# A change to a kernel

A Trainium2 kernel in raw Bass. Each change is traced through the code before it is run; then its result is given, and at the end why.

## The inputs

The reference program's inputs, by name, type and shape:

~~~text
x: float32 [16, 128, 128]
ctx_1024: float32 [16, 128, 128]
g_xattn: float32 [2]
g_ffn: float32 [2]
L0_xattn_w_q: float32 [128, 128]
L0_xattn_b_q: float32 [128]
L0_xattn_w_k: float32 [128, 128]
L0_xattn_b_k: float32 [128]
L0_xattn_w_v: float32 [128, 128]
L0_xattn_b_v: float32 [128]
L0_xattn_w_o: float32 [128, 128]
L0_xattn_b_o: float32 [128]
L0_ffn_gate_w: float32 [128, 64]
L0_ffn_shared_gate_w: float32 [128, 1]
L0_ffn_shared_gate_up_w: float32 [128, 512]
L0_ffn_shared_down_w: float32 [256, 128]
L0_ffn_expert_gate_up_w: float32 [64, 128, 128]
L0_ffn_expert_down_w: float32 [64, 64, 128]
L1_xattn_Wq: float32 [128, 128]
L1_xattn_bq: float32 [128]
L1_xattn_Wk: float32 [128, 128]
L1_xattn_bk: float32 [128]
L1_xattn_Wv: float32 [128, 128]
L1_xattn_bv: float32 [128]
L1_xattn_Wo: float32 [128, 128]
L1_xattn_bo: float32 [128]
L1_ffn_W: float32 [128, 128]
L1_ffn_b: float32 [128]
L1_ffn_V_r: float32 [128, 32]
L1_ffn_C: float32 [128, 32]
~~~

## The kernel

This version passes the check below. Parts that the changes do not touch are left out, as marked.

~~~python
from contextlib import ExitStack
import numpy as np
import concourse.bass as bass
from concourse import mybir
F32 = mybir.dt.float32
F16 = mybir.dt.float16
BF16 = mybir.dt.bfloat16
I32 = mybir.dt.int32
I16 = mybir.dt.int16
ALU = mybir.AluOpType
ACT = mybir.ActivationFunctionType
AXX = mybir.AxisListType.X
P = 128
NB = 16
D = 128
# ... lines 16 to 44 left out
def program(nc, x, ctx, consts, wqkvo, bcol, brow, gates, gate_w, sgu, sdown, egu, edown,
            ffn_wt, ffn_vt, ffn_ct, out):
    with ExitStack() as es:
        def sb(name, shape, dt=F32):
            return es.enter_context(nc.sbuf_tensor(name, shape, dt))
        def sem(name):
            return es.enter_context(nc.semaphore(name))
# ... lines 52 to 58 left out
        NBO = 3 * D
        BIG = sb("BIG", [P, 8192])
        BR = BIG[:, 0:NBO]
        BR_rest = BIG[:, NBO:2 * NBO]
        BR_part = BIG[:, 2 * NBO:3 * NBO].bitcast(BF16).rearrange("p (k n) -> p k n", k=2)
        B3 = sb("B3", [P, NBO], BF16)
# ... lines 65 to 73 left out
        CXB = sb("CXB", [P, 2, D])
        XN = sb("XN", [P, 2, D])
        XC = sb("XC", [P, 2, 2 * D])
        HL = sb("HL", [P, 2, 2, P], F16)
        SEL = sb("SEL", [P, 2, 2, G, P], F16)
        QS = sb("QS", [P, 512], F16)
        STORE_A = sb("STORE_A", [P, 2048])
        STORE_B = sb("STORE_B", [P, 2048])
        QM = STORE_A[:, :].bitcast(F16).rearrange("p (b g j q) -> p b g j q", b=2, g=G, j=J)
        KS = sb("KS", [P, 2, G, P], F16)
        VM = sb("VM", [P, 2, G, D])
        VM_p = VM[:, :, :, :].rearrange("p b g d -> p b (g d)")
        VM_blocks = [bass.AP(v.tensor, v.offset, [v.ap[0], [32, J], [D + DH, G], [1, DH]]) for v in (VM_p[:, 0, :], VM_p[:, 1, :])]
        NM = sb("NM", [P, G, J], BF16)
        E = STORE_B[:, :].rearrange("p (g n) -> p g n", g=G)
        RD = sb("RD", [P, D])
        CN = sb("CN", [P, 2, D])
        STATS = sb("STATS", [P, 2, 6])
        MV = sb("MV", [P, NB, 2])
        MV_now = sb("MV_now", [P, 2])
        RS3 = sb("RS3", [P, NB, 1])
        RS = RS3[:, :, 0]
        VE = sb("VE", [P, NB])
        TB = sb("TB", [P, NB, ROW])
        XNT = sb("XNT", [P, T])
        GW = sb("GW", [P, EXPERTS + 1])
        SGU = sb("SGU", [P, 2 * FS])
        SD = sb("SD", [P, 2, D])
        EGU = sb("EGU", [P, EXPERTS, 2 * FE])
        ED = sb("ED", [P, EXPERTS // 2, D])
        ROUTE = sb("ROUTE", [P, 4, NB, EXPERTS])
        LG = ROUTE[:, 0, :, :]
        LM = sb("LM", [P, NB, EXPERTS])
        MASK = sb("MASK", [P, NB, EXPERTS], BF16)
        POS = ROUTE[:, 1, :, :]
        COUNT = ROUTE[:, 2, :, :]
        SLOT3 = ROUTE[:, 3, :, :].rearrange("p n e -> p (n e)").bitcast(I16).rearrange("p (w n e) -> p w n e", w=2, n=NB)
        SLOT, HI = SLOT3[:, 0, :, :], SLOT3[:, 1, :, :]
        LOW = sb("LOW", [P, NB, EXPERTS], I16)
        TOP = sb("TOP", [P, NB, 8])
        SUMS = sb("SUMS", [P, NB])
        SG = sb("SG", [P, NB])
        HOT = BIG[:, :].bitcast(F16).rearrange("p (w n g s e) -> p w n g s e", w=2, n=NB, g=NG, s=DIG)
        GA = BIG[:, :].rearrange("p (c r) -> p c r", r=ROW)
        IDX = sb("IDX", [P, NG, DIG, EG])
        IDF = sb("IDF", [P, CH])
        IDI = sb("IDI", [P, CH], I32)
        OWNP = sb("OWNP", [P, DIG, 2, EG])
        WD = sb("WD", [P, CH, 2])
        DST = sb("DST", [P, CH], I32)
        XG = STORE_A[:, :].rearrange("p (b s n) -> p b s n", b=2, s=DIG)
        TG = sb("TG", [P, 512])
        H1 = sb("H1", [P, 512])
        AH = sb("AH", [P, EG // 2, 2, CAP])
        YT = sb("YT", [P, DIG, DIG, EG // 2, 2])
        YS = ROUTE[:, :, :, :].rearrange("p a n e -> p (a n e)").rearrange("p (c d) -> p c d", d=D)
        TS_ = STORE_B[:, 0:1024].rearrange("p (c n) -> p c n", c=2)
        HS = STORE_B[:, 1024:2048].rearrange("p (c n) -> p c n", c=2)
        SH = sb("SH", [P, 4, D])
        PART = YS[:, 0:2 * TOPK, :].rearrange("p (b k) d -> p b (k d)", b=2)
        HALF = H1[:, :]
        QUARTER = TG[:, 0:256]
        YSUM = sb("YSUM", [P, 2, D])
        STATS_T = sb("STATS_T", [P, 2, 6])
        MV_T = sb("MV_T", [P, 2, 2])
        VAR_T = sb("VAR_T", [P, 2, 1])
        RS_T = sb("RS_T", [P, 2, 1])
        minus_half = sb("minus_half", [P, NB])
        FIRST = sb("FIRST", [1, 1])
        NTOP = sb("NTOP", [P, NB])
        TOPX = sb("TOPX", [P, NB, TOPK])
        ZERO = PART[:, 0, :]
        WF = sb("WF", [P, D])
        FWT = sb("FWT", [P, D])
        FVC = sb("FVC", [32, 2, D])
        zrow = sb("zrow", [1, ROW])
        OT = EGU[:, 0:8, :].rearrange("p (b n) d -> p b n d", b=2)
        ld_con, ld_w, ld_b, ld_moe, ld_ffn = (sem(n) for n in ("ld_con", "ld_w", "ld_b", "ld_moe", "ld_ffn"))
        ld_shared = sem("ld_shared")
        ld_x = [sem(f"ld_x{m}") for m in range(4)]
# ... lines 154 to 160 stand in the diff
        qs_mm, q_stacked = sem("qs_mm"), sem("q_stacked")
        q_masked, q_masked3 = sem("q_masked"), sem("q_masked3")
        ks_mm, k_stacked = sem("ks_mm"), sem("k_stacked")
        v_mm, v_done = sem("v_mm"), sem("v_done")
        recip_done, ctx_done, o_mm, x_done, stat_done, mv_done = (
            sem(n) for n in ("recip_done", "ctx_done", "o_mm", "x_done", "stat_done", "mv_done"))
        aggr_done, funcs_set = sem("aggr_done"), sem("funcs_set")
        zero_set, zero_st = sem("zero_set"), sem("zero_st")
        e_var, e_rs, e_xn, e_tr, e_xt = (sem(n) for n in ("e_var", "e_rs", "e_xn", "e_tr", "e_xt"))
        m_lg, m_lgc, m_top, m_exp, m_step, m_mask, m_less, m_inv = (
            sem(n) for n in ("m_lg", "m_lgc", "m_top", "m_exp", "m_step", "m_mask", "m_less", "m_inv"))
        m_scan, m_w, m_dest, m_raw, m_slot = sem("m_scan"), sem("m_w"), sem("m_dest"), sem("m_raw"), sem("m_slot")
        m_pos, m_hot, m_ids, m_idx = sem("m_pos"), sem("m_hot"), sem("m_ids"), sem("m_idx")
        m_tab, m_tabw = sem("m_tab"), sem("m_tabw")
        g_in = [sem(f"g_in{g}") for g in range(NG)]
        g_tr, g_xt, g_up, g_tanh, g_h1, g_act, g_dn, g_yt, g_bk, g_ys, g_wd, g_own = (
            sem(n) for n in ("g_tr", "g_xt", "g_up", "g_tanh", "g_h1", "g_act", "g_dn", "g_yt", "g_bk", "g_ys", "g_wd", "g_own"))
        y_st = sem("y_st")
        h_mm, h_tanh, h_h1, h_act, h_dn, h_sh, h_x = (sem(n) for n in ("h_mm", "h_tanh", "h_h1", "h_act", "h_dn", "h_sh", "h_x"))
        p_in = [sem("p_in0"), sem("p_in1")]
        p_first, p_step, p_sum, p_x, p_stat, p_aggr, p_var, p_rs = (
            sem(n) for n in ("p_first", "p_step", "p_sum", "p_x", "p_stat", "p_aggr", "p_var", "p_rs"))
        f_mm, f_x = sem("f_mm"), sem("f_x")
        f_st = [sem("f_st0"), sem("f_st1")]
        x_v = x.rearrange("(n p) d -> p n d", p=P)
        ctx_v = ctx.rearrange("(n p) d -> n p d", p=P)
        out_v = out.rearrange("(m n p) d -> m p n d", p=P, n=4)
        parts_z = parts.rearrange("(b a r) d -> b a (r d)", b=NB, a=P)
        egu_v = egu.rearrange("(b e) h f -> b h e f", b=NB)
        edown_v = edown.rearrange("(b k u) i h -> b (u i) k h", b=NB, u=2)
        parts_v = parts.rearrange("(n p k) d -> n p (k d)", p=P, k=TOPK)
        def wait(eng, semaphore, value):
            if isinstance(value, int) and value <= 0:
                return
            eng.wait_ge(semaphore, value)
        def over_batches(eng, layer, step, peeled=1):
            def pair(i, last):
                for p in range(2):
                    step(i, p, NB * layer + 2 * i + p, last)
            pair(0, False)
            with eng.Fori(1, NB // 2 - peeled) as i:
                pair(i, False)
            for i in range(NB // 2 - peeled, NB // 2):
                pair(i, i == NB // 2 - 1)
        block = es.enter_context(nc.Block())
        @block.sync
        def _(sp):
            sp.dma_start(X[:, 0:4, :], x_v[:, 0:4, :]).then_inc(ld_x[0], 16)
            sp.dma_start(CON[:, :], consts).then_inc(ld_con, 16)
            def ctx_tile(i, p, B, last):
                wait(sp, tr_mm, B - 1)
                b = i * 2 + p
                sp.dma_start(CXB[:, p, :], ctx_v[b, :, :]).then_inc(cx_in[p], 16)
            for p in range(2):
                ctx_tile(0, p, p, False)
            for m in range(1, 4):
                sp.dma_start(X[:, 4 * m:4 * m + 4, :], x_v[:, 4 * m:4 * m + 4, :]).then_inc(ld_x[m], 16)
            sp.dma_start(GW[:, :], gate_w).then_inc(ld_shared, 16)
            sp.dma_start(SGU[:, :], sgu).then_inc(ld_shared, 16)
            sp.dma_start(SD[:, :, :], sdown.rearrange("(c p) d -> p c d", p=P)).then_inc(ld_shared, 16)
            sp.wait_ge(zero_set, 2)
            sp.dma_start(table[0:1, :], zrow[:, :]).then_inc(zero_st, 16)
            def later_loads(b):
                ne, nk = EXPERTS // NB, EXPERTS // 2 // NB
                sp.dma_start(EGU[:, bass.ds(b * ne, ne), :], egu_v[b, :, :, :]).then_inc(ld_moe, 16)
                sp.dma_start(ED[:, bass.ds(b * nk, nk), :], edown_v[b, :, :, :]).then_inc(ld_moe, 16)
                sp.dma_start(parts_z[b, :, :], ZERO).then_inc(zero_st, 16)
            for b in range(2):
                later_loads(b)
            with sp.Fori(1, NB // 2) as i:
                for p in range(2):
                    ctx_tile(i, p, i * 2 + p, False)
                    later_loads(i * 2 + p)
            rows_v = table[1:T + 1, :].rearrange("(n p) r -> p n r", p=P)
            sp.wait_ge(e_xn, 4)
            sp.dma_start(rows_v[:, :, 0:D], TB[:, :, 0:D]).then_inc(m_tabw, 16)
            sp.wait_ge(m_w, 1)
            sp.wait_ge(m_dest, 1)
            sp.dma_start(rows_v[:, :, D:ROW], TB[:, :, D:ROW]).then_inc(m_tabw, 16)
            for p in range(2):
                ctx_tile(0, p, NB + p, False)
            sp.wait_ge(y_st, 16 * CH)
            def parts_tile(i, p, n):
                if isinstance(n, int):
                    wait(sp, p_first, n - 1)
                else:
                    wait(sp, p_step, 2 * n - 7)
                sp.dma_start(PART[:, p, :], parts_v[i * 2 + p, :, :]).then_inc(p_in[p], 16)
            for p in range(2):
                parts_tile(0, p, p)
            for p in range(2):
                parts_tile(1, p, 2 + p)
                ctx_tile(1, p, NB + 2 + p, False)
            with sp.Fori(2, NB // 2) as i:
                for p in range(2):
                    parts_tile(i, p, i * 2 + p)
                    ctx_tile(i, p, i * 2 + (NB + p), False)
            for m in range(4):
                sp.wait_ge(f_x, m + 1)
                sp.dma_start(out_v[m], OT[:, m % 2, :, :]).then_inc(f_st[m % 2], 16)
            for s in f_st:
                sp.wait_ge(s, 32)
        @block.gpsimd
        def _(pool):
            def rsqrt_of_variances(turn, lo, hi):
                pool.wait_ge(e_var, turn)
                pool.tensor_tensor(RS[:, lo:hi], VE[:, lo:hi], minus_half[:, lo:hi], ALU.pow).then_inc(e_rs, 1)
            pool.memset(ones_b[:, :], 1.0).then_inc(const_set, 1)
            pool.memset(minus_half[:, :], -0.5).then_inc(p_rs, 1)
            pool.memset(SEL[:, :, :, :, :], 0.0).then_inc(sel_zero, 1)
            pool.memset(VM[:, :, :, :], 0.0).then_inc(vm_zero, 1)
            pool.wait_ge(p_rs, 1)
            rsqrt_of_variances(1, 0, 4)
            pool.memset(ones_d[:, :, :], 0.0).then_inc(const_set, 1)
            pool.wait_ge(const_set, 2)
            for g in range(G):
                pool.memset(ones_d[:, g, g * DH:(g + 1) * DH], 1.0).then_inc(const_set, 1)
            pool.memset(B3[:, :], 0.0).then_inc(const_set, 1)
            pool.memset(zrow[:, :], float(T * TOPK)).then_inc(const_set, 1)
            pool.memset(AH[:, :, :, :], 0.0).then_inc(const_set, 1)
# ... lines 281 to 286 stand in the diff
            pool.wait_ge(m_scan, 1)
            pool.tensor_tensor(TB[:, :, D + EXPERTS:ROW], COUNT[:, :, :],
                               CON[:, C_TOK8:C_TOK8 + NB].rearrange("p (n o) -> p n o", o=1).to_broadcast([P, NB, EXPERTS]),
                               ALU.add).then_inc(m_dest, 1)
            pool.wait_ge(m_exp, 4)
            pool.wait_ge(m_inv, 1)
            pool.tensor_tensor(TB[:, :, D:D + EXPERTS], LM[:, :, :],
                               SUMS[:, :].rearrange("p (n o) -> p n o", o=1).to_broadcast([P, NB, EXPERTS]),
                               ALU.mult).then_inc(m_w, 1)
            pool.wait_ge(zero_st, 16 * (NB + 1))
            pool.wait_ge(m_tabw, 32)
            for g in range(NG):
                pool.wait_ge(m_idx, 1)
                for s in range(DIG):
                    c = g * DIG + s
                    pool.indirect_dma_start(GA[:, c, :], None, table[:, :],
                                            bass.IndirectOffsetOnAxis(ap=IDI[:, c:c + 1], axis=0)).then_inc(g_in[g], 16)
            for g in range(NG):
                pool.wait_ge(g_wd, g + 1)
                for s in range(DIG):
                    c = g * DIG + s
                    pool.wait_ge(g_ys, 2 * g + s // 4 + 1)
                    pool.indirect_dma_start(parts[:, :], bass.IndirectOffsetOnAxis(ap=DST[:, c:c + 1], axis=0),
                                            YS[:, c, :], None, bounds_check=T * TOPK - 1,
                                            oob_is_err=False).then_inc(y_st, 16)
            def tile_sum(i, p, n):
                pool.wait_ge(p_in[p], i * 16 + 16)
                wait(pool, p_sum, n - 2)
                pool.tensor_tensor(HALF[:, :], PART[:, p, 0:512], PART[:, p, 512:1024], ALU.add).then_inc(p_step, 1)
                pool.wait_ge(p_step, n * 2 - 3)
                pool.tensor_tensor(QUARTER[:, :], HALF[:, 0:256], HALF[:, 256:512], ALU.add).then_inc(p_step, 1)
                pool.wait_ge(p_step, n * 2 - 2)
                wait(pool, p_x, n - 1)
                pool.tensor_tensor(YSUM[:, p, :], QUARTER[:, 0:128], QUARTER[:, 128:256], ALU.add).then_inc(p_sum, 1)
            def tile_rsqrt(p, n):
                pool.wait_ge(p_var, n + 1)
                wait(pool, xn_done, n + (NB - 1))
                pool.tensor_tensor(RS_T[:, p, :], VAR_T[:, p, :], minus_half[:, 0:1], ALU.pow).then_inc(p_rs, 1)
            for p in range(2):
                tile_rsqrt(p, p)
                tile_sum(1, p, 2 + p)
            with pool.Fori(2, NB // 2) as i:
                for p in range(2):
                    tile_rsqrt(p, i * 2 + (p - 2))
                    tile_sum(i, p, i * 2 + p)
            for p in range(2):
                tile_rsqrt(p, NB - 2 + p)
            rsqrt_of_variances(5, 0, 12)
            rsqrt_of_variances(6, 12, NB)
        @block.tensor
        def _(pe):
            def output_biases():
                pe.wait_ge(ld_w, 16)
                pe.wait_ge(ld_ffn, 48)
                for layer in range(2):
                    pe.matmul(bank[6][:, layer * D:(layer + 1) * D], BC[:, layer, 2:3].to_broadcast([P, P]),
                              W[:, layer, 3, :], start=True, stop=True)
                pe.matmul(bank[6][:, 2 * D:3 * D], FVC[:, 0, :], FVC[:, 1, :], start=True, stop=True).then_inc(bias_mm, 1)
            def transposes(layer, i, p, B, o=7):
                wait(pe, xn_done, B + 1)
                pe.wait_ge(cx_in[p], i * 16 + (NB // 2 * layer + 1) * 16)
                if o == 7:
                    wait(pe, split_done, B)
                    wait(pe, x_done, B - 3)
                pe.transpose(bank[o][:, 0:D], XN[:, p, :], ident)
                pe.transpose(bank[o][:, D:2 * D], CXB[:, p, :], ident).then_inc(tr_mm, 1)
            def v_project(layer, p, B, o=7):
                pe.matmul(bank[o][:, 0:D], XC[:, p, D:2 * D], W[:, layer, 2, :], start=True, stop=True).then_inc(v_mm, 1)
            def qk_project(layer, p, B, o=7):
                wait(pe, xc_done, B + 1)
                for which in range(2):
                    mm = pe.matmul(bank[o][:, (1 + which) * D:(2 + which) * D], W[:, layer, which, :],
                                   XC[:, p, which * D:(which + 1) * D], start=True, stop=True)
                mm.then_inc(qk_mm, 1)
            def stack(which, done, o=4):
                for g in range(G):
                    for part in range(2):
                        mm = pe.matmul(bank[o][:, g * P:(g + 1) * P], SEL[:, which, part, g, :], HL[:, which, part, :],
                                       start=(part == 0), stop=(part == 1))
                mm.then_inc(done, 1)
# ... lines 367 to 405 left out
            def o_project(layer, p, B, read, value):
# ... lines 407 to 410 left out
                pe.matmul(bank[7][:, 0:D], ones_b[:, :], B3[:, off:off + D], start=False, stop=True).then_inc(o_mm, 1)
# ... lines 412 to 425 left out
            def last_products(m):
                pe.wait_ge(e_xt, 4 + m + 1)
                for n in range(4):
# ... lines 429 to 431 left out
                    mm = pe.matmul(bank[m][:, n * P:(n + 1) * P], ones_b[:, :], B3[:, 2 * D:NBO],
# ... lines 433 to 435 left out
            def attention(layer):
# ... lines 437 to 453 left out
                if layer == 0:
                    pe.wait_ge(const_set, 9)
# ... lines 456 to 460 left out
                def step(i, p, B, last):
                    q = 1 - p
                    end = last and p == 1
                    first = isinstance(i, int) and i == 0 and p == 0
                    for g in range(G):
                        if layer == 0 and isinstance(i, int) and B == 1 and g == 1:
                            pe.wait_ge(bias_set, 2)
                        if g < 2:
                            max_pass(p, g + 2, B)
                        elif not end:
# ... lines 471 to 473 left out
                        elif not end:
                            scores(q, 0, B + 1)
                        if g == 3 and layer == 0 and isinstance(i, int) and B == 1:
                            pe.wait_ge(bias_set, 3)
                        if g == 3 and not first:
                            if not last:
                                o_project(layer, q, B - 1, split_done, B + 3)
                            elif p == 0:
# ... lines 482 to 486 left out
                        elif not first:
# ... lines 488 to 500 left out
                        if layer == 0 and first and g == 3:
# ... lines 502 to 559 left out
            def expert_in(g):
                pe.wait_ge(g_in[g], 16 * DIG)
                for h in range(2):
                    if g == 1:
                        pe.wait_ge(g_xt, h + 1)
                    elif g > 1:
# ... lines 566 to 643 left out
        def _(act):
            act.dma_start(W[:, 0, :, :], wqkvo[:, 0, :, :]).then_inc(ld_w0, 16)
            act.dma_start(BC[:, :, :], bcol).then_inc(ld_w0, 16)
            act.wait_ge(const_set, 1)
# ... lines 648 to 650 left out
            act.dma_start(BR[:, :], brow.rearrange("(a n) -> a n", a=1).to_broadcast([P, NBO])).then_inc(ld_b, 16)
# ... lines 652 to 697 left out
            def attention(layer):
# ... lines 699 to 710 left out
                if layer == 0:
                    act.wait_ge(ld_b, 32)
                    act.activation(TH[:, :], GT[:, :], ACT.Tanh).then_inc(gates_done, 1)
                exponentials(0, B0)
                def step(i, p, B, last):
                    end = last and p == 1
                    q = 1 - p
                    for g in range(G):
# ... lines 719 to 724 left out
                        elif not end:
# ... lines 726 to 786 left out
            expert_in(1)
            expert_out(0)
            expert_tanh(1)
            expert_in(2)
            expert_out(1)
            expert_tanh(2)
            expert_in(3)
            expert_out(2)
            expert_tanh(3)
            expert_out(3)
            shared_tanh(2, 0)
            shared_tanh(2, 1)
            shared_tanh(3, 0)
            shared_tanh(3, 1)
            attention(1)
            transposed_tiles(1, 3)
        @block.vector
        def _(dve):
            def variances(lo, hi):
                dve.tensor_scalar(VE[:, lo:hi], MV[:, lo:hi, 1], EPS, None, ALU.add).then_inc(e_var, 1)
            def normalised(layer, i, p, B):
                wait(dve, tr_mm, B - 1)
                b = i * 2 + p
                if layer == 0:
                    mean, scale = MV[:, b, 0:1], RS3[:, b, :]
                else:
                    dve.wait_ge(p_rs, B + (2 - NB))
                    mean, scale = MV_T[:, p, 0:1], RS_T[:, p, :]
                dve.tensor_scalar(XN[:, p, :], X[:, b, :], mean, scale, ALU.subtract, ALU.mult).then_inc(xn_done, 1)
            def tile_add(i, p, n):
                wait(dve, p_sum, n - 1)
                b = i * 2 + p
                dve.scalar_tensor_tensor(out=X[:, b, :], in0=YSUM[:, p, :], scalar=1.0, in1=X[:, b, :],
                                         op0=ALU.mult, op1=ALU.add).then_inc(p_x, 1)
            def before_tile_statistics(n):
                dve.wait_ge(p_x, n + 1)
                wait(dve, p_aggr, n - 1)
            def tile_statistics(i, p, n):
                dve.bn_stats(STATS_T[:, p, :], X[:, i * 2 + p, :]).then_inc(p_stat, 1)
            def before_tile_variance(n):
                dve.wait_ge(p_stat, n + 1)
                wait(dve, xn_done, n + (NB - 1))
            def tile_variance(p, n):
                dve.bn_aggr(MV_T[:, p, :], STATS_T[:, p, :]).then_inc(p_aggr, 1)
            def tile_variance_out(p, n):
                dve.wait_ge(p_aggr, n + 1)
                wait(dve, p_rs, n)
                dve.tensor_scalar(VAR_T[:, p, :], MV_T[:, p, 1:2], EPS, None, ALU.add).then_inc(p_var, 1)
            def input_statistics(lo, hi):
                for n in range(lo, hi + 1):
                    if n < hi:
                        if n >= 2:
                            dve.wait_ge(mv_done, n - 1)
                        dve.bn_stats(STATS[:, n % 2, :], X[:, n, :]).then_inc(stat_done, 1)
                    if n > lo:
                        dve.wait_ge(stat_done, n)
                        dve.bn_aggr(MV[:, n - 1, :], STATS[:, (n - 1) % 2, :]).then_inc(mv_done, 1)
            dve.wait_ge(ld_x[0], 16)
            input_statistics(0, 4)
            dve.wait_ge(mv_done, 4)
            variances(0, 4)
            dve.wait_ge(e_rs, 1)
            for p in range(2):
                normalised(0, 0, p, p)
            dve.wait_ge(ld_con, 16)
            dve.tensor_scalar(negid_b[:, :], ident, -1.0, None, ALU.mult).then_inc(dve_set, 1)
            dve.tensor_copy(tri_b[:, :], CON[:, C_TRI:C_TRI + P])
            dve.tensor_scalar(off_b[:, :], ident, -float(CAP), None, ALU.mult)
            dve.tensor_copy(DIGS[:, :, :, :], CON[:, C_DIG:C_DIG + DIG].rearrange("p (g s o) -> p g s o", g=1, o=1)
                            .to_broadcast([P, NG, DIG, EG])).then_inc(dve_set, 1)
            dve.wait_ge(sel_zero, 1)
            rows = ident.rearrange("p (j g d) -> p g j d", j=J, g=G)
            for part in range(2):
                for t in range(2):
                    for which, term in ((0, 2 * t + part), (1, 2 * part + t)):
                        out_rows = SEL[:, which, part, :, :].rearrange("p g (j t d) -> p g j t d", j=J, t=4)
                        ins = dve.tensor_copy(out_rows[:, :, :, term, :], rows)
            ins.then_inc(sel_set, 1)
            def output_biases():
                dve.wait_ge(bias_mm, 1)
# ... lines 867 to 888 stand in the diff
                dve.tensor_reduce(NM[:, g, :], bank[g % 2][:, :].rearrange("p (j k) -> p j k", j=J), AXX,
                                  ALU.max).then_inc(max_got, 1)
            def low_parts(layer, B, o=7):
                wait(dve, hi_done, B + 1)
                for which in range(2):
                    ins = dve.scalar_tensor_tensor(out=HL[:, which, 1, :], in0=bank[o][:, (1 + which) * D:(2 + which) * D],
                                                   scalar=BC[:, layer, which:which + 1], in1=HL[:, which, 0, :],
                                                   op0=ALU.add, op1=ALU.subtract)
                ins.then_inc(split_done, 1)
            def q_mask(p, B):
                wait(dve, q_stacked, B + 1)
                wait(dve, score_mm, B * 4 - 4)
                for j in range(J - 1):
                    ins = dve.tensor_scalar(QM[:, p, :, j, :], QS[:, :].rearrange("p (g q) -> p g q", g=G),
                                            CON[:, C_QUAD + j:C_QUAD + j + 1], None, ALU.mult)
                ins.then_inc(q_masked, 1)
            def reciprocals(p, B):
                wait(dve, pv_mm, B * 4 + 4)
                wait(dve, ctx_done, B)
                dve.reciprocal(RD[:, :], bank[5 + p][:, D:2 * D]).then_inc(recip_done, 1)
            def normalise_context(p, B):
                wait(dve, recip_done, B + 1)
                dve.tensor_tensor(CN[:, p, :], bank[5 + p][:, 0:D], RD[:, :], ALU.mult).then_inc(ctx_done, 1)
            def residual(layer, i, p, B):
                wait(dve, o_mm, B + 1)
                b = i * 2 + p
                dve.scalar_tensor_tensor(out=X[:, b, :], in0=bank[7][:, 0:D], scalar=TH[:, layer:layer + 1],
                                         in1=X[:, b, :], op0=ALU.mult, op1=ALU.add).then_inc(x_done, 1)
            def before_statistics(layer, B):
                wait(dve, x_done, B + 1)
                wait(dve, mv_done, B + (NB - 1))
            def before_mean_variance(layer, B):
                wait(dve, stat_done, B + (NB + 1))
                wait(dve, mv_done, B + NB)
            def statistics(layer, i, p, B):
                dve.bn_stats(STATS[:, p, :], X[:, i * 2 + p, :]).then_inc(stat_done, 1)
            def mean_variance(layer, i, p, B):
                dve.bn_aggr(MV_now[:, :], STATS[:, p, :]).then_inc(aggr_done, 1)
            def keep_mean_variance(layer, i, p, B):
                wait(dve, aggr_done, B + 1)
                dve.tensor_copy(MV[:, i * 2 + p, :], MV_now[:, :]).then_inc(mv_done, 1)
            routing_steps = [0]
            def link(ins):
                routing_steps[0] += 1
                ins.then_inc(m_step, 1)
                dve.wait_ge(m_step, routing_steps[0])
            def next_tiles(layer, m):
                dve.wait_ge(e_rs, 2 * layer + m // 3 + 3)
                for t in range(4 * m, 4 * m + 4):
                    ins = dve.tensor_scalar(TB[:, t, 0:D], X[:, t, :], MV[:, t, 0:1], RS[:, t:t + 1],
                                            ALU.subtract, ALU.mult)
                ins.then_inc(e_xn, 1)
            def best(m):
                c = slice(4 * m, 4 * m + 4)
                dve.wait_ge(m_lgc, m + 1)
                for t in range(4 * m, 4 * m + 4):
                    ins = dve.max(TOP[:, t, :], LG[:, t, :])
                link(ins)
                for t in range(4 * m, 4 * m + 4):
                    ins = dve.match_replace(POS[:, t, :], TOP[:, t, :], LG[:, t, :], -3.0e38)
                dve.tensor_scalar(NTOP[:, c], TOP[:, c, 0], -1.0, None, ALU.mult).then_inc(m_top, 1)
                dve.wait_ge(m_top, m + 1)
                dve.tensor_tensor(MASK[:, c, :], POS[:, c, :], LG[:, c, :], ALU.not_equal).then_inc(m_mask, 1)
            def last_out(m):
                dve.wait_ge(f_mm, m + 1)
                if m >= 2:
                    dve.wait_ge(f_st[m % 2], 16)
                dve.scalar_tensor_tensor(out=OT[:, m % 2, :, :].rearrange("p n d -> p (n d)"), in0=bank[m][:, :],
                                         scalar=TH[:, 3:4], in1=X[:, 4 * m:4 * m + 4, :].rearrange("p n d -> p (n d)"),
                                         op0=ALU.mult, op1=ALU.add).then_inc(f_x, 1)
            next_work = (best, last_out)
            def attention(layer):
                B0 = NB * layer
                def first_sum(n):
                    dve.wait_ge(p_in[n], 16)
                    dve.tensor_reduce(YSUM[:, n, :], PART[:, n, :].rearrange("p (k d) -> p d k", k=TOPK), AXX,
                                      ALU.add).then_inc(p_first, 1)
                    dve.wait_ge(p_first, n + 1)
                def first_tile(n):
                    tile_add(n // 2, n % 2, n)
                    before_tile_statistics(n)
                    tile_statistics(n // 2, n % 2, n)
                    before_tile_variance(n)
                    tile_variance(n % 2, n)
                    tile_variance_out(n % 2, n)
                if layer > 0:
                    first_sum(0)
                    first_tile(0)
                    shared_out(3)
                    normalised(1, 0, 0, B0)
                    first_sum(1)
                    first_tile(1)
                low_parts(layer, B0)
                if layer > 0:
                    normalised(1, 0, 1, B0 + 1)
                    first_tile(2)
                q_mask(0, B0)
                low_parts(layer, B0 + 1, 6)
                maxima(0, B0)
                maxima(1, B0)
                def step(i, p, B, last):
                    q = 1 - p
                    end = last and p == 1
                    first = isinstance(i, int) and i == 0
                    one_back = i - 1 if p == 0 else i
                    alone = first and p == 0
# ... lines 995 to 1002 stand in the diff
                            maxima(g + 2, B)
                        elif not end:
                            maxima(g - 2, B + 1)
                        if g == 0:
                            if not last and layer == 1 and p == 1:
                                normalised(layer, i + 1, p, B + 2)
                            if not first:
                                before_statistics(layer, B - 2)
                            if not end:
                                q_mask(q, B + 1)
                            if not first:
                                statistics(layer, i - 1, p, B - 2)
# ... lines 1015 to 1040 stand in the diff
                            variances(0, 12)
                        if last and p == 0 and g >= 2:
                            next_tiles(layer, g - 2)
                        if end and g == 0:
                            next_tiles(layer, 2)
                        if end and g == 3:
                            next_work[layer](0)
                        if layer == 0 and alone:
                            if g < 3:
                                dve.wait_ge(ld_x[g + 1], 16)
                                input_statistics(4 * g + 4, 4 * g + 8)
                            else:
                                output_biases()
                        elif layer == 0 and first:
# ... lines 1055 to 1063 stand in the diff
                B1 = B0 + NB - 1
                reciprocals(1, B1)
                normalise_context(1, B1)
                for p in range(2):
                    if p == 1:
                        residual(layer, n, p, B1 - 1 + p)
                    before_statistics(layer, B1 - 1 + p)
                    statistics(layer, n, p, B1 - 1 + p)
                    before_mean_variance(layer, B1 - 1 + p)
                    mean_variance(layer, n, p, B1 - 1 + p)
                    keep_mean_variance(layer, n, p, B1 - 1 + p)
                dve.wait_ge(mv_done, NB * (layer + 2))
                variances(12, NB)
                next_work[layer](1)
                next_tiles(layer, 3)
            attention(0)
            best(2)
            flat = "p n e -> p (n e)"
            def slots(h):
                c = slice(8 * h, 8 * h + 8)
                dve.wait_ge(m_pos, h + 1)
                dve.tensor_scalar(SLOT[:, c, :].rearrange(flat), bank[6 + h][:, :], float(CAP), None,
                                  ALU.add).then_inc(m_slot, 1)
                dve.wait_ge(m_slot, h + 1)
                dve.tensor_scalar(LOW[:, c, :], SLOT[:, c, :], DIG - 1, None, ALU.bitwise_and)
                link(dve.tensor_scalar(HI[:, c, :], SLOT[:, c, :], 3, None, ALU.logical_shift_right))
            def one_hots(t):
                for w, digit in ((0, HI), (1, LOW)):
                    of_tile = digit[:, t, :].rearrange("p (g o e) -> p g o e", g=NG, o=1)
                    ins = dve.tensor_tensor(HOT[:, w, t, :, :, :], of_tile.to_broadcast([P, NG, DIG, EG]),
                                            DIGS[:, :, :, :], ALU.is_equal)
                ins.then_inc(m_raw, 1)
            slots(0)
            for t in range(4):
                one_hots(t)
            best(3)
            for t in range(4, 8):
                one_hots(t)
            dve.wait_ge(m_mask, 4)
            dve.tensor_tensor_scan(COUNT[:, :, :].rearrange(flat), MASK[:, :, :].rearrange(flat),
                                   MASK[:, :, :].rearrange(flat), 0.0, ALU.add, ALU.bypass).then_inc(m_scan, 1)
            dve.wait_ge(m_less, 1)
            dve.tensor_tensor(TOPX[:, :, :], TOP[:, :, :], TOP[:, :, 0:1].to_broadcast([P, NB, TOPK]),
                              ALU.subtract).then_inc(m_less, 1)
            slots(1)
            for t in range(8, NB):
                one_hots(t)
                if t == 9:
                    dve.wait_ge(m_less, 3)
                    link(dve.tensor_reduce(SUMS[:, :], TOPX[:, :, :], AXX, ALU.add))
                    link(dve.reciprocal(SUMS[:, :], SUMS[:, :]))
                    dve.tensor_scalar(SUMS[:, :], SUMS[:, :], TH[:, 2:3], 0.5, ALU.mult, ALU.mult).then_inc(m_inv, 1)
            dve.wait_ge(m_ids, 1)
            own = CON[:, C_OWN:C_OWN + EG]
            link(dve.tensor_tensor(IDX[:, :, :, :], bank[5][:, :].rearrange("p (g s e) -> p g s e", g=NG, s=DIG),
                                   own.rearrange("p (o u e) -> p o u e", o=1, u=1).to_broadcast([P, NG, DIG, EG]), ALU.mult))
            link(dve.tensor_reduce(IDF[:, :].rearrange("p (g s) -> p g s", g=NG), IDX[:, :, :, :], AXX, ALU.add))
            dve.tensor_copy(IDI[:, :], IDF[:, :]).then_inc(m_idx, 1)
            link(dve.tensor_scalar(SG[:, :], SG[:, :], 0.25, 0.25, ALU.mult, ALU.add))
            def shared_hidden(m, c):
                dve.wait_ge(h_tanh, 2 * m + c + 1)
                dve.wait_ge(h_mm, 4 * m + 2 * c + 2)
                wait(dve, h_dn, m)
                dve.scalar_tensor_tensor(out=HS[:, c, :], in0=TS_[:, c, :], scalar=1.0, in1=bank[4 * c][:, :],
                                         op0=ALU.add, op1=ALU.mult).then_inc(h_h1, 1)
                dve.wait_ge(h_h1, 2 * m + c + 1)
                dve.tensor_tensor(HS[:, c, :], HS[:, c, :], bank[4 * c + 1][:, :], ALU.mult).then_inc(h_act, 1)
            def shared_out(m):
                dve.wait_ge(h_dn, m + 1)
                wait(dve, h_x, m)
                dve.tensor_tensor(SH[:, :, :], bank[4][:, :].rearrange("p (n d) -> p n d", n=4),
                                  SG[:, 4 * m:4 * m + 4].rearrange("p (n o) -> p n o", o=1).to_broadcast([P, 4, D]),
                                  ALU.mult).then_inc(h_sh, 1)
                dve.wait_ge(h_sh, m + 1)
                dve.scalar_tensor_tensor(out=X[:, 4 * m:4 * m + 4, :], in0=SH[:, :, :], scalar=TH[:, 2:3],
                                         in1=X[:, 4 * m:4 * m + 4, :], op0=ALU.mult, op1=ALU.add).then_inc(h_x, 1)
            def slot_data(g):
                dve.wait_ge(g_in[g], 16 * DIG)
                mine = GA[:, g * DIG:(g + 1) * DIG, D:ROW].rearrange("p s (w e) -> p s w e", w=2)[:, :, :, EG * g:EG * g + EG]
                link(dve.tensor_tensor(OWNP[:, :, :, :], mine,
# ... lines 1144 to 1201 left out
    data = {
        "x": a(x).reshape(T, D),
        "ctx": a(ctx_1024).reshape(T, D),
        "consts": shape_constants(),
        "wqkvo": np.stack([np.stack(w[0:4], 1) for w in layers], 1),
        "bcol": np.stack([np.stack(w[4:7], 1) for w in layers], 1),
# ... lines 1208 to 1228 left out
~~~

## The check

Each version is built for the chip and then run in the instruction-level simulator with its race detector on. The run must end, and the outputs must be finite and agree with the reference within bounds. A version can fail by a data race, a semaphore race, a deadlock, NaN or inf, wrong values, a read of memory that it has not written, or a refusal by the build. The simulator fills memory that was never written with NaN and refuses most reads of bytes that still belong to an earlier tile.

## Change 1, to the kernel above

~~~diff
--- before.py
+++ after.py
@@ -154,7 +154,7 @@
         ld_w0, sel_zero, vm_zero, sel_set = sem("ld_w0"), sem("sel_zero"), sem("vm_zero"), sem("sel_set")
         cx_in = [sem("cx_in0"), sem("cx_in1")]
         const_set, dve_set, bias_mm, bias_set = sem("const_set"), sem("dve_set"), sem("bias_mm"), sem("bias_set")
-        gates_done = sem("gates_done")
+        gates_done, bias_part = sem("gates_done"), sem("bias_part")
         max_mm, max_got, score_mm, exp_done, pv_mm = (sem(n) for n in ("max_mm", "max_got", "score_mm", "exp_done", "pv_mm"))
         xn_done, tr_mm, xc_done = sem("xn_done"), sem("tr_mm"), sem("xc_done")
         qk_mm, hi_done, split_done = sem("qk_mm"), sem("hi_done"), sem("split_done")
@@ -281,6 +281,21 @@
             pool.memset(ZERO, 0.0).then_inc(zero_set, 1)
             pool.wait_ge(const_set, 9)
             pool.memset(zrow[:, 0:D + EXPERTS], 0.0).then_inc(zero_set, 1)
+            pool.wait_ge(bias_set, 2)
+            pool.tensor_copy(BR_part[:, 0, :], BR[:, :]).then_inc(bias_part, 1)
+            pool.wait_ge(bias_part, 1)
+            pool.tensor_tensor(BR_rest[:, :], BR[:, :], BR_part[:, 0, :], ALU.subtract).then_inc(bias_part, 1)
+            pool.wait_ge(bias_part, 2)
+            pool.tensor_copy(BR_part[:, 1, :], BR_rest[:, :]).then_inc(bias_part, 1)
+            pool.wait_ge(bias_part, 3)
+            pool.tensor_tensor(BR[:, :], BR_rest[:, :], BR_part[:, 1, :], ALU.subtract).then_inc(bias_part, 1)
+            pool.wait_ge(bias_part, 4)
+            pool.tensor_copy(B3[0:1, 0:NBO], BR_part[0:1, 0, :]).then_inc(bias_part, 1)
+            pool.wait_ge(bias_part, 5)
+            pool.tensor_copy(B3[32:33, 0:NBO], BR_part[32:33, 1, :]).then_inc(bias_part, 1)
+            pool.wait_ge(bias_part, 6)
+            pool.tensor_copy(B3[64:65, 0:NBO], BR[64:65, :]).then_inc(bias_set, 1)
+            pool.wait_ge(bias_set, 3)
             rsqrt_of_variances(2, 4, NB)
             rsqrt_of_variances(3, 0, 12)
             rsqrt_of_variances(4, 12, NB)
@@ -867,22 +882,6 @@
                 dve.wait_ge(ld_b, 32)
                 dve.tensor_tensor(WF[:, :], bank[6][:, 2 * D:3 * D], FWT[:, :], ALU.add).then_inc(bias_set, 1)
                 dve.tensor_tensor(BR[:, 0:2 * D], bank[6][:, 0:2 * D], BR[:, 0:2 * D], ALU.add).then_inc(bias_set, 1)
-            def bias_parts(second):
-                if not second:
-                    dve.wait_ge(bias_set, 2)
-                    dve.tensor_copy(BR_part[:, 0, :], BR[:, :]).then_inc(dve_set, 1)
-                    dve.wait_ge(dve_set, 3)
-                    dve.tensor_tensor(BR_rest[:, :], BR[:, :], BR_part[:, 0, :], ALU.subtract).then_inc(dve_set, 1)
-                    dve.wait_ge(dve_set, 4)
-                    dve.tensor_copy(BR_part[:, 1, :], BR_rest[:, :]).then_inc(dve_set, 1)
-                    return
-                dve.wait_ge(dve_set, 5)
-                dve.tensor_tensor(BR[:, :], BR_rest[:, :], BR_part[:, 1, :], ALU.subtract).then_inc(dve_set, 1)
-                dve.wait_ge(dve_set, 6)
-                dve.wait_ge(const_set, 9)
-                dve.tensor_copy(B3[0:1, 0:NBO], BR_part[0:1, 0, :])
-                dve.tensor_copy(B3[32:33, 0:NBO], BR_part[32:33, 1, :])
-                dve.tensor_copy(B3[64:65, 0:NBO], BR[64:65, :]).then_inc(bias_set, 1)
             def maxima(g, B):
                 wait(dve, max_mm, B * 4 + (g + 1))
                 wait(dve, score_mm, B * 4 + (g - 3))
@@ -995,8 +994,10 @@
                     arriving = layer == 1 and not last and not (isinstance(i, int) and B + 3 >= 2 * NB)
                     ni, n = i + 1 + p, B + (3 - NB)
                     for g in range(G):
+                        if g == 2 and arriving:
+                            before_tile_statistics(n)
                         if g == 3 and arriving:
-                            before_tile_statistics(n)
+                            before_tile_variance(n)
                         if g == 0 and not last and (layer == 0 or p == 0):
                             normalised(layer, i + 1, p, B + 2)
                         if g < 2:
@@ -1015,26 +1016,27 @@
                         if g == 1:
                             if not first:
                                 before_mean_variance(layer, B - 2)
+                            if arriving:
+                                tile_add(ni, q, n)
                             if not alone:
                                 reciprocals(q, B - 1)
                             if not first:
                                 mean_variance(layer, i - 1, p, B - 2)
-                                keep_mean_variance(layer, i - 1, p, B - 2)
                             if not alone:
                                 normalise_context(q, B - 1)
+                            if not first:
+                                keep_mean_variance(layer, i - 1, p, B - 2)
                         if g == 2:
                             if not last:
                                 low_parts(layer, B + 2)
                             if arriving:
-                                tile_add(ni, q, n)
+                                tile_statistics(ni, q, n)
                         if g == 3:
                             if arriving:
-                                tile_statistics(ni, q, n)
-                                before_tile_variance(n)
+                                tile_variance(q, n)
                             if not alone:
                                 residual(layer, one_back, q, B - 1)
                             if arriving:
-                                tile_variance(q, n)
                                 tile_variance_out(q, n)
                         if last and p == 0 and g == 0:
                             dve.wait_ge(mv_done, NB * (layer + 1) + 12)
@@ -1055,9 +1057,7 @@
                             if g == 0:
                                 dve.wait_ge(mv_done, NB)
                                 variances(4, NB)
-                            elif g < 3:
-                                bias_parts(g == 2)
-                            else:
+                            elif g == 3:
                                 dve.wait_ge(e_rs, 2)
                 over_batches(dve, layer, step, peeled=layer + 1)
                 n = NB // 2 - 1
~~~

### Trace

1. The hunks in order.
- Hunk 1 adds semaphore `bias_part`.
- Hunk 2 gives Pool seven new instructions on `BR`, `BR_rest`, `BR_part` (all inside `BIG`) and `B3`. They are guarded by `bias_set` 2, `bias_part` 1 to 6 and `bias_set` 3, ahead of `rsqrt_of_variances(2, 4, NB)`.
- Hunk 3 removes `bias_parts` from Vector, with waits `bias_set` 2, `dve_set` 3 to 6 and `const_set` 9.
- Hunk 4 moves `before_tile_statistics` to g=2 and puts `before_tile_variance` at the top of g=3.
- Hunk 5 moves `tile_add` to g=1, `tile_statistics` to g=2, `tile_variance` ahead of `residual`, and `keep_mean_variance` behind `normalise_context`.
- Hunk 6 drops the `bias_parts` calls and keeps `dve.wait_ge(e_rs, 2)` at g=3.

2. Does Pool read `BR` only once it is complete? Columns 0 to 255 are written by the second `output_biases` add, which raises `bias_set` to 2. Columns 256 to 383 come from the DMA on `ld_b`, and Vector waits `ld_b` 32 before both adds. Two is reachable only after the second add, because Pool's own increment comes later in its program. `pool.wait_ge(bias_set, 2)` therefore covers both writers.

3. Pool's chain, by value. The copy to part 0 gives `bias_part` 1, the subtraction into `BR_rest` 2, part 1 gives 3, and the subtraction back into `BR` 4. The `B3[0:1]` copy gives 5, `B3[32:33]` 6, and `B3[64:65]` raises `bias_set` to 3. Each value is waited before the next instruction. That matters because the Trainium skill's GPSIMD page warns that consecutive Pool instructions are not a barrier between the Q7 cores. The overwrite of `BR` follows wait 3, after both earlier readers of `BR` have finished. Float offsets 0-383, 384-767 and 768-1151 do not overlap; `BR_part` holds 2·384 bf16 in 384 floats.

4. Are the operands legal on Pool? All are SBUF, none PSUM, which GPSIMD may not touch. Elementwise arithmetic goes through fp32, so fp32 minus bf16 is the same arithmetic as on Vector. The skill states no rule against mixed input dtypes or single-partition copies at 32 and 64, and source and destination partitions agree. Some doubt remains only over a builder refusal, which no printed line suggests.

5. The `B3` memset: does it precede the row copies? `const_set` counts `ones_b` 1, `ones_d` 2, four blocks 6, `B3` 7, `zrow` 8, `AH` 9. Pool already executes `pool.wait_ge(const_set, 9)` before the second `zrow` memset, above the new code.

6. `bias_set` now has two incrementing engines. Can a wait be met by different increments? The third increment is issued only after Pool has seen 2, so the order is fixed: WF, BR, B3. Tensor waits 2 at B=1, g=1 and 3 at B=1, g=3 before `o_project`. Value 3 requires the `B3[64:65]` copy, which follows waits on both other rows. No substitution is possible.

7. The removed waits. `dve_set` now ends at 2. The printed lines hold no wait above 2 other than the removed ones; left-out lines cannot be judged. The lost `const_set` 9 on Vector also ordered it after the `AH` memset. Vector still waits `e_rs` 2, whose increment comes from a Pool instruction behind `const_set` 9.

8. `BIG` is later `HOT`, written by `one_hots` on Vector, and `GA`. Formerly Vector itself read `BR`. Is Pool's last read ordered before those writes? Pool waits `bias_set` 3 before the second rsqrt, that rsqrt raises `e_rs` to 2, and Vector waits `e_rs` 2 at B=1, g=3, long before `one_hots`. The chain holds.

9. Deadlock around layer 0, B=1. Vector at g=3 runs `residual` for B=0, waiting `o_mm` 1. Tensor's `o_project` waits `bias_set` 3. Pool needs only `bias_set` 2, issued by Vector at B=0, g=3. Pool then needs `e_var` 2, issued at B=1, g=0 by `variances(4, NB)`. Vector's `e_rs` 2 wait follows both, so no cycle closes. Normalising tile 4 comes at B=2, after that wait.

10. `tile_add` a group earlier: can it wait on something Vector has yet to do? At layer 1, n=B-13. First trip B=16: n=3, ni=1, q=1, tile 3. B=17: n=4, ni=2, q=0. Last B=28: n=15, ni=7, q=1.
`tile_add(n)` waits `p_sum` n-1, Pool's `tile_sum(n)`. At g=0 of the same step Vector already normalises tile n-1, waiting `p_rs` B+4-16 = n+1. That value comes from `tile_rsqrt(n-1)`, placed after `tile_sum(n)` in Pool's stream. For B=16, `p_rs` 4 is `tile_rsqrt(2)`, behind `tile_sum(3)`; a middle trip, B=22, is tile 8 behind `tile_sum(9)`; the last, tile 14, runs after the loop. Thus g=0 already requires what g=1 now requires.

11. The statistics chain. At g=2, `before_tile_statistics(n)` waits `p_x` n+1, raised by `tile_add` at g=1 under the same `arriving`, and `p_aggr` n-1, the aggregation of tile n-2 that read the same `STATS_T` slot. At g=3, `before_tile_variance(n)` waits `p_stat` n+1, raised at g=2, and `xn_done` n+15, which frees `MV_T[q]` of tile n-2. At step B=n+13 tile n-1 is normalised, so the count is n+16. `tile_variance_out` keeps its `p_aggr` n+1 and `p_rs` n waits; `p_rs` n is `tile_rsqrt(n-2)`, the reader of that `VAR_T` slot. `tile_add` at g=1 neighbours no instruction on `X` tile n; `statistics` works on tile B-18.

12. `keep_mean_variance` after `normalise_context`: could `MV_now` be overwritten first? `mean_variance` of the next step is preceded by `before_mean_variance`, waiting `mv_done` B+14 in terms of its own B, reached when tile B-3 was kept, one step before. `keep` waits `aggr_done` itself. `normalise_context` waits `recip_done` and touches only `RD`, `CN` and PSUM. The `mv_done` NB·(layer+1)+12 wait at the last p=0, g=0 needs tile 11, kept at step 13, g=1. Reached.

13. Weighing. No cycle, unordered access or lost wait appears in the printed lines. The riskiest new access is Pool's read of `BR` and `BR_part` in `BIG`, later overwritten by Vector's `HOT`; `pool.wait_ge(bias_set, 3)` followed by Vector's `e_rs` 2 closes it. What remains is a hidden `dve_set` wait or a builder refusal of a Pool operand, both unsupported. The forecast is a pass.

Verdict before the run: it passes the check (chance of passing: 88 in 100).

### Result

The version passed the check.

## Why change 1 passed

A near version failed with a data race:

~~~text
RaceCondition: Serialization hazard (Pool instruction with Q7 core 0 reading SBUF partitions 64-79 then Pool instruction with Q7 core 4 reading SBUF partitions 64-79): the earlier instruction is Pool instruction #27 and engine Pool is only synchronized with Pool instructions through #26 when the current instruction issues; two Q7 cores both reading, or both writing, the same 16 SBUF partitions at the same time can corrupt data and hang the Pool engine (seen on trn2 hardware). Make the Pool engine wait for the earlier instruction's completion before it issues the current one.
Earlier instruction:
[cut]
~~~

From that version to this one:

~~~diff
--- before.py
+++ after.py
@@ -296,4 +296,5 @@
             pool.wait_ge(bias_part, 6)
             pool.tensor_copy(B3[64:65, 0:NBO], BR[64:65, :]).then_inc(bias_set, 1)
+            pool.wait_ge(bias_set, 3)
             rsqrt_of_variances(2, 4, NB)
             rsqrt_of_variances(3, 0, 12)
~~~

The place most likely to break is the end of Pool's new chain. `pool.tensor_copy(B3[64:65, 0:NBO], BR[64:65, :])` starts at partition 64, so Q7 cores counted from the operand's start make it core 0's work on partitions 64-79. The next compute instruction, in `rsqrt_of_variances(2, 4, NB)`, reads `VE` and `minus_half` on all 128 partitions from start 0, so core 4 reads 64-79.

`pool.wait_ge(e_var, 2)` orders Vector's write, not Pool's own copy. The near version differs only by lacking `pool.wait_ge(bias_set, 3)`. Its message names core 0 then core 4 reading 64-79, with Pool synchronized only through #26. The earlier instruction's text is cut, but the `B3[64:65]` copy is the only Pool compute instruction whose operands start at partition 64, and the wait for `bias_part` 6 synchronizes Pool through the copy just before it. So #27 is the `B3[64:65]` copy, and the later one is the power operation that follows it.

The deciding rule comes from the message: two cores may not both read, or both write, the same 16 partitions at once. The skill page adds only that consecutive Pool instructions are no barrier between cores. Inside the chain, the `bias_part` waits 1 to 6 keep the same order. In the kernel before the change, these copies ran on Vector, so no Q7 core read for them.

The read of `BR` also comes before `e_rs` 2, and so before `HOT` overwrites `BIG`.

On a chip. No chip run of this version is shown, and a pass in the simulator leaves that open.

The trace in hindsight. The forecast was right. Steps 3 and 8 decided it: each new Pool instruction after the first waits for the one before, and `bias_set` 3 precedes the second power operation. The reason was incomplete: step 3 used the warning about unsynchronised cores for data dependencies only, and no step noticed that an operand starting at 64 gives core 0 the partitions that core 4 reads next. Step 13 values the wait for the later `HOT` overwrite alone. The result settles step 4's doubt about a builder refusal, and step 7's about a left-out `dve_set` wait as far as the check goes.

To carry over. When work moves to Pool with operands that start at a partition other than 0, check that each neighbouring Pool instruction with a different start waits for its completion, even where the two only read and share no data.
